# A change to a kernel

A Trainium2 kernel in raw Bass. Each change is traced through the code before it is run; then its result is given, and at the end why.

## The inputs

From the reference program:

~~~python
kernel_name = 'mk_decoder_preln_d2_seqx_r4_1bd807'
~~~

The reference program's inputs, by name, type and shape:

~~~text
x: float32 [8, 256, 256]
ctx_1024: float32 [8, 77, 256]
mask_1x1xSxS2_fk1: float32 [1, 1, 256, 77]
L0_attn_w_qkv: float32 [768, 256]
L0_attn_b_qkv: float32 [768]
L0_attn_qn_w: float32 [16]
L0_attn_kn_w: float32 [16]
L0_attn_w_proj: float32 [256, 256]
L0_attn_b_proj: float32 [256]
L0_xattn_Wq: float32 [256, 256]
L0_xattn_Wk: float32 [256, 256]
L0_xattn_Wv: float32 [256, 256]
L0_xattn_gq: float32 [16]
L0_xattn_bq: float32 [16]
L0_xattn_gk: float32 [16]
L0_xattn_bk: float32 [16]
L0_xattn_Wo: float32 [256, 256]
L0_xattn_bo: float32 [256]
L0_ffn_centroids: float32 [16, 256]
L0_ffn_expert_biases: float32 [16]
L0_ffn_Wr: float32 [16, 256, 256]
L0_ffn_br: float32 [16, 256]
L0_ffn_Ws: float32 [2, 256, 256]
L0_ffn_bs: float32 [2, 256]
L1_attn_Wq: float32 [256, 256]
L1_attn_bq: float32 [256]
L1_attn_Wk: float32 [256, 256]
L1_attn_bk: float32 [256]
L1_attn_Wv: float32 [256, 256]
L1_attn_bv: float32 [256]
L1_attn_Wo: float32 [256, 256]
L1_attn_bo: float32 [256]
L1_attn_head_mask: float32 [16]
L1_xattn_wq_w: float32 [256, 256]
L1_xattn_wq_b: float32 [256]
L1_xattn_wk_w: float32 [256, 256]
L1_xattn_wk_b: float32 [256]
L1_xattn_wv_w: float32 [256, 256]
L1_xattn_wv_b: float32 [256]
L1_xattn_dense_w: float32 [256, 256]
L1_xattn_dense_b: float32 [256]
L1_ffn_sim_matrix: float32 [256, 8]
L1_ffn_gates: float32 [8]
L1_ffn_q_proj: float32 [8, 256, 128]
L1_ffn_k_proj: float32 [8, 256, 128]
L1_ffn_v_proj: float32 [8, 256, 128]
L1_ffn_o_proj: float32 [8, 128, 256]
~~~

## The kernel

This version passes the check below. Parts that the changes do not touch are left out, as marked.

~~~python
import numpy as np
from contextlib import ExitStack, contextmanager
import concourse.bass as bass
from concourse import mybir
fp32 = mybir.dt.float32
bf16 = mybir.dt.bfloat16
ALU = mybir.AluOpType
ACT = mybir.ActivationFunctionType
AX = mybir.AxisListType
B, S, C = 8, 256, 256
SK = 77
H, DH = 16, 16
P = 128
T = B * S // P
PARTS = 6
# ... lines 16 to 27 left out
class Signal:
    def __init__(self, sem, per_batch, opening=0):
        self.sem = sem
        self.per_batch = per_batch
        self.opening = opening
    def after(self, b, n):
        value = b * self.per_batch + n + self.opening
        assert isinstance(value, int) or value.min_val > 0
        return value
# ... lines 37 to 46 left out
def at(i, n=1):
    if isinstance(i, int):
        return slice(i, i + n)
    return bass.ds(i, n)
def tokens(b, t, n=1):
    return at(2 * (0 if isinstance(b, int) and b == B else b) + t, n)
def self_attention(nc, shared, name, wqkv, bqkv, wo, qk_gain, wait_late=None, start_others=None, at_end=None):
    x = shared.x
    with ExitStack() as ctx:
# ... lines 56 to 75 left out
        parts = [sb(f"parts_{n}", [P, 2 * H, PARTS, DH], bf16) for n in "qk"]
# ... lines 77 to 91 left out
        def stack_rows(u, n):
            return stacks[u][1 - n // 4][0:PARTS * DH, 4 * (n % 4):4 * (n % 4) + 4, :]
# ... lines 94 to 139 left out
        def _(pool):
# ... lines 141 to 159 left out
            for u in range(2):
                nc.gpsimd.memset(stacks[u][1][PARTS * DH:P], 1.0).then_inc(ones_done.sem, 1)
# ... lines 162 to 175 left out
        def _(sp):
            def max_row(b, u):
                sp.wait_ge(max_t_done.sem, max_t_done.after(b, 1))
                for part in range(2):
                    row = PARTS * DH + part
# ... lines 181 to 188 left out
        def _(pe):
# ... lines 190 to 198 left out
            def project(b):
                pe.wait_ge(xn_t_done.sem, xn_t_done.after(b, 1))
                if isinstance(b, int) and b == 1:
# ... lines 202 to 213 left out
            def stack(b, u):
                for n in range(8):
# ... lines 216 to 220 left out
                    for h in range(4):
                        for t in range(2):
                            src = parts[which][:, t * H + 4 * (n % 4) + h].rearrange("p a d -> p (a d)")
                            last = nc.tensor.transpose(stack_bank(n)[0:PARTS * DH, h, t * P:(t + 1) * P], src, shared.ident_bf[:, :])
                    last.then_inc(stack_in_psum.sem, 1)
            def maxima(b, u, h):
# ... lines 227 to 234 left out
                for t in range(2):
                    last = nc.tensor.matmul(max_bank[h % 2][:, t, :], q[0:PARTS * DH, h, t * P:(t + 1) * P],
                                            k[0:PARTS * DH, h, :], start=True, stop=True)
# ... lines 238 to 244 left out
            def scores(b, u, p, left):
# ... lines 246 to 254 left out
                rows = PARTS * DH + 2
# ... lines 256 to 277 left out
            def main(b, u, steps, left=3):
                for p in steps:
# ... lines 280 to 283 left out
                    if p == 0 and not (isinstance(b, int) and b == 0):
# ... lines 285 to 289 left out
            def batch(b, u, left=3):
# ... lines 291 to 306 left out
                if left >= 1:
                    main(b + 1, 1 - u, FIRST_STEPS, min(3, B - 2 - b) if isinstance(b, int) else 3)
# ... lines 309 to 340 left out
        def _(act):
# ... lines 342 to 362 left out
            def even_stacks(b, u):
                for n in range(0, 8, 2):
                    act.wait_ge(stack_in_psum.sem, stack_in_psum.after(b, n + 1))
                    nc.scalar.activation(stack_rows(u, n), stack_bank(n)[0:PARTS * DH], ACT.Copy).then_inc(even_stack_done.sem, 1)
# ... lines 367 to 418 left out
        def _(dve):
# ... lines 420 to 462 left out
            def odd_stacks(b, u):
                for n in range(1, 8, 2):
                    dve.wait_ge(stack_in_psum.sem, stack_in_psum.after(b, n + 1))
                    nc.vector.tensor_copy(stack_rows(u, n), stack_bank(n)[0:PARTS * DH]).then_inc(odd_stack_done.sem, 1)
# ... lines 467 to 486 left out
            def main(b, u, steps, left=3):
                for p in steps:
# ... lines 489 to 500 left out
                    if p == 0 and not (isinstance(b, int) and b == 0):
# ... lines 502 to 510 left out
            def batch(b, u, left=3):
# ... lines 512 to 522 left out
                if left >= 1:
                    main(b + 1, 1 - u, FIRST_STEPS, min(3, B - 2 - b) if isinstance(b, int) else 3)
# ... lines 525 to 562 left out
def cross_attention(nc, shared, name, ctx_dram, wq, wkv, wo, bqkv=None, mask=None, gain=None, offset=None, at_end=None):
    x = shared.x
    masked = mask is not None
    with ExitStack() as ctx:
# ... lines 567 to 588 left out
        parts = [sb("parts_q", [P, 2 * H, PARTS, DH], bf16), sb("parts_k", [P, H, PARTS, DH], bf16)]
        q_stack = sb("q_stack", [PARTS * DH, H, S], bf16)
        k_stack = sb("k_stack", [PARTS * DH, H, SK], bf16)
# ... lines 592 to 600 left out
        ring = [ps(f"ring{n}", [P, 2, 2 * S]) for n in range(2)]
# ... lines 602 to 632 left out
        q_stack_in_psum = signal("q_stack_in_psum", 2)
        k_stack_done = signal("k_stack_done", 1)
        q_low_stack_done = signal("q_low_stack_done", 1)
        q_high_stack_done = signal("q_high_stack_done", 1)
# ... lines 637 to 650 left out
        qk_ready = qk_done if masked else normed
        n_qk_ready = 2 if masked else 1
# ... lines 653 to 666 left out
        def _(pool):
# ... lines 668 to 691 left out
            def batch(b, u, left=4):
                if masked:
# ... lines 694 to 698 left out
                if left >= 2:
                    split_rest(b + 2, u)
                    if not masked:
                        split_low(b + 2)
            for u in range(2):
                nc.gpsimd.memset(qk[u][:, 2 * H:3 * H, :], 0.0).then_inc(zeros_done.sem, 1)
                pool.wait_ge(zeros_done.sem, 2 * u + 1)
                nc.gpsimd.memset(v[u][:, :, DH:2 * DH], 1.0 if masked else 0.0).then_inc(zeros_done.sem, 1)
# ... lines 707 to 714 left out
            if not masked:
# ... lines 716 to 725 left out
        def _(pe):
# ... lines 727 to 751 left out
            def stack(b):
                pe.wait_ge(low_done.sem, low_done.after(b, 2))
                out = ring[0][:, :, :].bitcast(bf16)
                for h in range(H):
                    last = nc.tensor.transpose(out[0:PARTS * DH, h // 8, SK_PAD * (h % 8):SK_PAD * (h % 8) + SK],
                                               parts[1][0:SK, h].rearrange("p a d -> p (a d)"), shared.ident_bf[0:SK, 0:SK])
                last.then_inc(k_stack_in_psum.sem, 1)
                for half in range(2):
                    if half == 1:
                        pe.wait_ge(k_stack_done.sem, k_stack_done.after(b, 1))
                    out = ring[1 - half][:, :, :].bitcast(bf16)
                    for h in range(8):
                        for t in range(2):
                            last = nc.tensor.transpose(out[0:PARTS * DH, h // 4, S * (h % 4) + t * P:S * (h % 4) + (t + 1) * P],
                                                       parts[0][:, t * H + 8 * half + h].rearrange("p a d -> p (a d)"), shared.ident_bf[:, :])
                    last.then_inc(q_stack_in_psum.sem, 1)
            def stacks_ready(b):
                pe.wait_ge(k_stack_done.sem, k_stack_done.after(b, 1))
                pe.wait_ge(q_low_stack_done.sem, q_low_stack_done.after(b, 1))
                pe.wait_ge(q_high_stack_done.sem, q_high_stack_done.after(b, 1))
            def sigmoid_scores(b, n):
                if n >= 2:
                    pe.wait_ge(probs_done.sem, probs_done.after(b, n - 1))
                for h in range(4):
                    last = nc.tensor.matmul(ring[n % 2][0:SK, h // 2, S * (h % 2):S * (h % 2) + S], k_stack[:, 4 * n + h, :],
                                            q_stack[:, 4 * n + h, :], start=True, stop=True)
                last.then_inc(scores_in_psum.sem, 1)
            def softmax_scores(b, n):
# ... lines 780 to 784 left out
                for h in range(8):
                    last = nc.tensor.matmul(ring[n % 2][:, h // 4, P * (h % 4):P * (h % 4) + SK],
                                            q_stack[:, 8 * half + h, t * P:(t + 1) * P], k_stack[:, 8 * half + h, :],
                                            start=True, stop=True)
                last.then_inc(scores_in_psum.sem, 1)
            def transpose_probs(b, n):
# ... lines 791 to 797 left out
                for h in range(4):
                    for t in range(2):
                        last = nc.tensor.transpose(ring[1 - n % 2][0:SK, h // 2, S * (h % 2) + t * P:S * (h % 2) + (t + 1) * P],
# ... lines 801 to 818 left out
            scores = softmax_scores if masked else sigmoid_scores
# ... lines 820 to 822 left out
                scores(b, 1)
            def batch(b, u, left=4):
                if left >= 3:
                    transpose_xn(b + 3)
                scores(b, 2)
                if not masked:
                    weigh(b, u, 0)
                scores(b, 3)
                if not masked:
                    weigh(b, u, 1)
                if left >= 3:
                    keys(b + 3, 1 - u, b + 2)
                    queries(b + 3)
                if masked:
                    for n in range(4):
                        transpose_probs(b, n)
                        if n >= 1:
                            weigh(b, u, n - 1)
                    weigh(b, u, 3)
                else:
                    weigh(b, u, 2)
                    weigh(b, u, 3)
                if left >= 1:
                    pe.wait_ge(probs_done.sem, probs_done.after(b, 4))
                    stack(b + 1)
                if left >= 2:
                    values(b + 2, u, b + 2 + min(left - 2, 1))
                if not masked:
                    output(b)
                if left >= 1:
                    first_scores(b + 1)
                if masked:
                    output(b)
            for opened in (probs_done, x_done):
                pe.sem_inc(opened.sem, 1)
            keys(0, 0, 0)
            for b in range(2):
                transpose_xn(b)
                queries(b)
            values(0, 0, 0)
            keys(1, 1, 1)
            values(1, 1, 1)
            stack(0)
            if masked:
                first_scores(0)
            keys(2, 0, 2)
            transpose_xn(2)
            queries(2)
            pe.wait_ge(zeros_done.sem, 4)
            if not masked:
                first_scores(0)
            with pe.Fori(0, (B - 4) // 2) as pair:
                for u in range(2):
                    batch(pair * 2 + u, u)
            for b in range(B - 4, B):
                batch(b, b % 2, B - 1 - b)
        @block.scalar
        def _(act):
            def xn_transposed(b):
                act.wait_ge(xn_t_in_psum.sem, xn_t_in_psum.after(b, 1))
                nc.scalar.activation(xn_t[:, :, :], q_bank[:, :, :], ACT.Copy).then_inc(xn_t_done.sem, 1)
            def projected(b, u):
                act.wait_ge(q_in_psum.sem, q_in_psum.after(b, 1))
                if not (isinstance(b, int) and b < 2):
                    act.wait_ge(rest_done.sem, rest_done.after(b - 1, 0))
                nc.scalar.activation(qk[u][:, 0:2 * H, :], q_bank[:, :, :].rearrange("p t (h d) -> p (t h) d", d=DH), ACT.Copy)\
                    .then_inc(qk_done.sem, 1)
                act.wait_ge(k_in_psum.sem, k_in_psum.after(b, 1))
                nc.scalar.activation(qk[u][0:SK, 2 * H:3 * H, :], kv_bank[0:SK, 0:C].rearrange("p (h d) -> p h d", d=DH), ACT.Copy)\
                    .then_inc(qk_done.sem, 1)
            def square(b, u):
                act.wait_ge(centred.sem, centred.after(b, 1))
                nc.scalar.activation(qk_sq[:, :, :], qk[u][:, :, :], ACT.Square).then_inc(sq_done.sem, 1)
            def head_rs_of(b):
                act.wait_ge(ss_done.sem, ss_done.after(b, 1))
                act.wait_ge(scaled.sem, scaled.after(b, 0))
                wait_apart(act)
                nc.scalar.preload_act_table_set(LN_EXP_TABLES)
                nc.scalar.activation(head_ln[:, :], head_ss[:, :], ACT.Ln, bias=shared.ln_eps[:, :], scale=1.0 / DH).then_inc(ln_done.sem, 1)
                act.wait_ge(ln_done.sem, ln_done.after(b, 1))
                nc.scalar.activation(head_rs[:, :], head_ln[:, :], ACT.Exp, scale=-0.5).then_inc(head_rs_done.sem, 1)
            def high(b, u):
                act.wait_ge(qk_ready.sem, qk_ready.after(b, n_qk_ready))
                for n in range(2):
                    first = (0, 2)[n]
                    heads = (2 * H, H)[n]
                    nc.scalar.activation(parts[n][:, :, first:first + 3, :], qk[u][:, HEADS_OF[n]].unsqueeze(2).broadcast_to([P, heads, 3, DH]),
                                         ACT.Copy).then_inc(high_done.sem, 1)
            def stack_k(b):
# ... lines 912 to 918 stand in the diff
            def sigmoids(b, which):
                for n in which:
                    act.wait_ge(scores_in_psum.sem, scores_in_psum.after(b, n + 1))
                    nc.scalar.activation(probs[:, 4 * n:4 * n + 4, :], ring[n % 2][0:SK].rearrange("p a (h s) -> p (a h) s", s=S),
                                         ACT.Sigmoid, scale=SCALE).then_inc(probs_done.sem, 1)
            def copy_attn(b):
                for pair in range(2):
                    act.wait_ge(attn_in_psum.sem, attn_in_psum.after(b, 2 * pair + 2))
                    nc.scalar.activation(attn[:, pair], work_bank[pair][:, :, :], ACT.Identity, bias=shared.bias_row[:, :]).then_inc(attn_done.sem, 1)
            def exponentials(b, n):
                t, half = n % 2, n // 2
                heads = slice(8 * half, 8 * half + 8)
                act.wait_ge(shifted_done.sem, shifted_done.after(b, n + 1))
                nc.scalar.activation(exps[:, t, heads, :], shifted[:, t, heads, :], ACT.Exp).then_inc(exps_done.sem, 1)
            def copy_probs(b, n):
                act.wait_ge(probs_in_psum.sem, probs_in_psum.after(b, n + 1))
                nc.scalar.activation(probs[:, 4 * n:4 * n + 4, :], ring[1 - n % 2][0:SK].rearrange("p a (h s) -> p (a h) s", s=S),
                                     ACT.Copy).then_inc(probs_done.sem, 1)
            def reciprocal(b, pair):
                act.wait_ge(den_done.sem, den_done.after(b, pair + 1))
                nc.scalar.activation(log_den[:, pair], den[:, pair], ACT.Ln).then_inc(log_done.sem, 1)
                act.wait_ge(log_done.sem, log_done.after(b, pair + 1))
                nc.scalar.activation(den[:, pair], log_den[:, pair], ACT.Exp, scale=-1.0).then_inc(recip_done.sem, 1)
            def batch(b, u, left=4):
# ... lines 943 to 951 stand in the diff
                        stack_k(b + 1)
                    reciprocal(b, 1)
                else:
                    if left >= 2:
                        head_rs_of(b + 2)
                    sigmoids(b, (0, 1))
                    if left >= 3:
                        xn_transposed(b + 3)
                    sigmoids(b, (2, 3))
                    if left >= 3:
                        projected(b + 3, 1 - u)
                    copy_attn(b)
                    if left >= 3:
# ... lines 965 to 972 stand in the diff
            xn_transposed(0)
            if masked:
                high(0, 0)
                xn_transposed(1)
            else:
                projected(0, 0)
                xn_transposed(1)
                square(0, 0)
                head_rs_of(0)
                projected(1, 1)
                high(0, 0)
# ... lines 984 to 990 stand in the diff
            if not masked:
                xn_transposed(2)
                projected(2, 0)
                square(2, 0)
            with act.Fori(0, (B - 4) // 2) as pair:
                for u in range(2):
                    batch(pair * 2 + u, u)
            for b in range(B - 4, B):
                batch(b, b % 2, B - 1 - b)
        @block.vector
        def _(dve):
            def moments(b):
                for t in range(2):
                    nc.vector.bn_stats(stats[:, t], x[:, tokens(b, t), :]).then_inc(stats_done.sem, 1)
                for t in range(2):
                    dve.wait_ge(stats_done.sem, stats_done.after(b, t + 1))
                    wait_apart(dve)
                    nc.vector.bn_aggr(mean_var[:, t], stats[:, t]).then_inc(moments_done.sem, 1)
            def normalise(b):
                dve.wait_ge(rstd_done.sem, rstd_done.after(b, 1))
                dve.wait_ge(moments_done.sem, moments_done.after(b, 2))
                dve.wait_ge(xn_t_in_psum.sem, xn_t_in_psum.after(b, 0))
                for t in range(2):
                    nc.vector.tensor_scalar(xn[:, t], x[:, tokens(b, t), :], mean_var[:, t, 0:1], rstd[:, t:t + 1],
                                            ALU.subtract, ALU.mult).then_inc(xn_done.sem, 1)
            def values(b, u):
                dve.wait_ge(v_in_psum.sem, v_in_psum.after(b, 1))
                v_src = kv_bank[0:SK, C:2 * C].rearrange("p (h d) -> p h d", d=DH)
                if masked:
                    nc.vector.tensor_tensor(v[u][:, :, 0:DH], v_src, bqkv[0:SK, 2 * C:3 * C].rearrange("p (h d) -> p h d", d=DH), ALU.add)\
                        .then_inc(v_done.sem, 1)
                else:
                    nc.vector.tensor_copy(v[u][:, :, 0:DH], v_src).then_inc(v_done.sem, 1)
            def projected(b, u):
                dve.wait_ge(k_in_psum.sem, k_in_psum.after(b, 1))
                if not (isinstance(b, int) and b < 2):
                    dve.wait_ge(rest_done.sem, rest_done.after(b - 1, 0))
                nc.vector.tensor_tensor(qk[u][0:SK, 2 * H:3 * H, :], kv_bank[0:SK, 0:C].rearrange("p (h d) -> p h d", d=DH),
                                        bqkv[0:SK, C:2 * C].rearrange("p (h d) -> p h d", d=DH), ALU.add).then_inc(qk_done.sem, 1)
                dve.wait_ge(q_in_psum.sem, q_in_psum.after(b, 1))
                nc.vector.tensor_tensor(qk[u][:, 0:2 * H, :].rearrange("p (t h) d -> p t (h d)", t=2), q_bank[:, :, :],
                                        bqkv[:, 0:C].unsqueeze(1).broadcast_to([P, 2, C]), ALU.add).then_inc(qk_done.sem, 1)
            def centre(b, u):
                dve.wait_ge(qk_done.sem, qk_done.after(b, 2))
                nc.vector.tensor_reduce(head_sum[:, :], qk[u][:, :, :], AX.X, ALU.add).then_inc(sum_done.sem, 1)
                dve.wait_ge(sum_done.sem, sum_done.after(b, 1))
                nc.vector.scalar_tensor_tensor(qk[u][:, :, :], head_sum[:, :].unsqueeze(2).broadcast_to([P, 3 * H, DH]), -1.0 / DH,
                                               qk[u][:, :, :], ALU.mult, ALU.add).then_inc(centred.sem, 1)
            def sum_squares(b):
                dve.wait_ge(sq_done.sem, sq_done.after(b, 1))
                nc.vector.tensor_reduce(head_ss[:, :], qk_sq[:, :, :], AX.X, ALU.add).then_inc(ss_done.sem, 1)
            def head_norm(b, u):
                dve.wait_ge(head_rs_done.sem, head_rs_done.after(b, 1))
                nc.vector.tensor_tensor(qk[u][:, :, :], qk[u][:, :, :], head_rs[:, :].unsqueeze(2).broadcast_to([P, 3 * H, DH]), ALU.mult)\
                    .then_inc(scaled.sem, 1)
                qk_t = qk[u][:, :, :].rearrange("p (t h) d -> p t h d", t=3)
                for before, op, what, after in ((scaled, ALU.mult, gain, gained), (gained, ALU.add, offset, normed)):
                    dve.wait_ge(before.sem, before.after(b, 1))
                    nc.vector.tensor_tensor(qk_t, qk_t, what[:, :, :].unsqueeze(2).broadcast_to([P, 3, H, DH]), op).then_inc(after.sem, 1)
            def middle(b):
                for n in range(2):
                    dve.wait_ge(rest_done.sem, rest_done.after(b, n + 1))
                    first, step = ((3, 2), (0, 5))[n]
                    heads = (2 * H, H)[n]
                    nc.vector.tensor_copy(parts[n][:, :, first:6:step, :], rest[:, HEADS_OF[n]].unsqueeze(2).broadcast_to([P, heads, 2, DH]))\
                        .then_inc(middle_done.sem, 1)
            def stack_q(b):
# ... lines 1058 to 1063 stand in the diff
                dve.wait_ge(scores_in_psum.sem, scores_in_psum.after(b, n + 1))
                src = ring[n % 2][:, :, :].rearrange("p a (h s) -> p (a h) s", s=P)[:, :, 0:SK]
                nc.vector.scalar_tensor_tensor(masked_scores[:, t, heads, :], src, SCALE, mask[:, t, :].unsqueeze(1).broadcast_to([P, 8, SK]),
                                               ALU.mult, ALU.add).then_inc(masked_done.sem, 1)
                dve.wait_ge(masked_done.sem, masked_done.after(b, n + 1))
                nc.vector.tensor_reduce(neg_max[:, t, heads], masked_scores[:, t, heads, :], AX.X, ALU.max, negate=True).then_inc(max_done.sem, 1)
            def divide(b, pair):
                dve.wait_ge(recip_done.sem, recip_done.after(b, pair + 1))
                nc.vector.tensor_tensor(attn[:, pair], work_bank[pair][:, :, :], den[:, pair], ALU.mult).then_inc(attn_done.sem, 1)
            def denominator(b, pair):
                dve.wait_ge(attn_in_psum.sem, attn_in_psum.after(b, 2 * pair + 2))
                wait_apart(dve)
                nc.vector.stream_shuffle(den[:, pair], work_bank[pair][:, :, :], [DH] * 32).then_inc(den_done.sem, 1)
            def residual(b):
                dve.wait_ge(out_in_psum.sem, out_in_psum.after(b, 1))
                xb = x[:, at(2 * b, 2), :]
                nc.vector.tensor_tensor(xb, work_bank[0][:, :, :], xb, ALU.add).then_inc(x_done.sem, 1)
            def batch(b, u, left=4):
                if masked:
                    mask_scores(b, 2)
                    mask_scores(b, 3)
                    if left >= 1:
                        middle(b + 1)
                    if left >= 4 or b + 4 == B:
                        moments(b + 4)
                    if left >= 3:
                        projected(b + 3, 1 - u)
                    if left >= 4 or b + 4 == B:
                        normalise(b + 4)
                    denominator(b, 0)
                    denominator(b, 1)
                    divide(b, 0)
                else:
                    if left >= 2:
                        head_norm(b + 2, u)
                    if left >= 4 or b + 4 == B:
                        moments(b + 4)
                    if left >= 3:
                        centre(b + 3, 1 - u)
                    if left >= 4 or b + 4 == B:
                        normalise(b + 4)
                    if left >= 3:
                        sum_squares(b + 3)
                if left >= 1:
                    stack_q(b + 1)
                if masked:
                    divide(b, 1)
                if left >= 2:
                    values(b + 2, u)
                if masked and left >= 1:
                    mask_scores(b + 1, 0)
                    mask_scores(b + 1, 1)
                residual(b)
                if not masked and left >= 2:
                    middle(b + 2)
            for done in (stats_done, moments_done, xn_done):
                dve.sem_inc(done.sem, 2)
            moments(1)
            normalise(1)
            dve.wait_ge(zeros_done.sem, 4)
            if masked:
                projected(0, 0)
                middle(0)
                values(0, 0)
                projected(1, 1)
                values(1, 1)
            else:
                centre(0, 0)
                sum_squares(0)
                values(0, 0)
                head_norm(0, 0)
                centre(1, 1)
                middle(0)
                values(1, 1)
                sum_squares(1)
            moments(2)
            if not masked:
                head_norm(1, 1)
            normalise(2)
            stack_q(0)
            if masked:
# ... lines 1145 to 1152 left out
            if not masked:
# ... lines 1154 to 1159 left out
def shared_and_routed_experts(nc, shared, name, centroids, bias, wr, ws, wb):
    x = shared.x
    with ExitStack() as ctx:
# ... lines 1163 to 1244 left out
        def _(pe):
# ... lines 1246 to 1272 left out
            def experts(b, u, n):
# ... lines 1274 to 1276 left out
                elif not (isinstance(b, int) and b == 0):
# ... lines 1278 to 1404 left out
def attention_of_experts(nc, shared, name, sim, gate, wq, wk, wv, wo, causal):
    x = shared.x
    with ExitStack() as ctx:
# ... lines 1408 to 1711 left out
        def _(act):
# ... lines 1713 to 1728 left out
            def exponentials(b):
                for t, tiles in enumerate(TILES_OF):
                    act.wait_ge(max_done.sem, max_done.after(b, t + 1))
                    nc.scalar.activation(exps[:, tiles, :], scores[:, tiles, :], ACT.Exp, bias=neg_max[:, t:t + 1],
                                         accum_out=total[:, t:t + 1]).then_inc(exps_done.sem, 1)
# ... lines 1734 to 1753 left out
            def batch(b, left=2):
                exponentials(b)
# ... lines 1756 to 1785 left out
        def _(dve):
# ... lines 1787 to 1840 left out
            def mask_inputs(b, u, n):
                dve.wait_ge(mask_in_psum.sem, mask_in_psum.after(b, n + 1))
                if n == 0 and not (isinstance(b, int) and b < 2):
# ... lines 1844 to 2171 left out
~~~

## The check

Each version is built for the chip and then run in the instruction-level simulator with its race detector on. The run must end, and the outputs must be finite and agree with the reference within bounds. A version can fail by a data race, a semaphore race, a deadlock, NaN or inf, wrong values, a read of memory that it has not written, or a refusal by the build. The simulator fills memory that was never written with NaN and refuses most reads of bytes that still belong to an earlier tile.

## Change 1, to the kernel above

~~~diff
--- before.py
+++ after.py
@@ -912,7 +912,7 @@
                 act.wait_ge(k_stack_in_psum.sem, k_stack_in_psum.after(b, 1))
                 src = ring[0][:, :, :].bitcast(bf16)[0:PARTS * DH].rearrange("p a (h s) -> p (a h) s", s=SK_PAD)
                 nc.scalar.activation(k_stack[:, :, :], src[:, :, 0:SK], ACT.Copy).then_inc(k_stack_done.sem, 1)
-            def stack_q(b):
+            def stack_high_q(b):
                 act.wait_ge(q_stack_in_psum.sem, q_stack_in_psum.after(b, 2))
                 nc.scalar.activation(q_stack[:, 8:16, :], ring[0][:, :, :].bitcast(bf16)[0:PARTS * DH].rearrange("p a (h s) -> p (a h) s", s=S),
                                      ACT.Copy).then_inc(q_high_stack_done.sem, 1)
@@ -943,9 +943,11 @@
                 if masked:
                     if left >= 3:
                         xn_transposed(b + 3)
-                    for n in range(4):
+                    for n in range(3):
                         exponentials(b, n)
-                    for n in range(4):
+                    copy_probs(b, 0)
+                    exponentials(b, 3)
+                    for n in range(1, 4):
                         copy_probs(b, n)
                     reciprocal(b, 0)
                     if left >= 1:
@@ -965,8 +967,8 @@
                         square(b + 3, 1 - u)
                     if left >= 1:
                         stack_k(b + 1)
-                if left >= 1:
-                    stack_q(b + 1)
+                    if left >= 1:
+                        stack_high_q(b + 1)
                 if left >= 2:
                     high(b + 2, u)
             act.wait_ge(zeros_done.sem, 4)
@@ -984,7 +986,8 @@
                 square(1, 1)
                 head_rs_of(1)
             stack_k(0)
-            stack_q(0)
+            if not masked:
+                stack_high_q(0)
             if masked:
                 xn_transposed(2)
             high(1, 1)
@@ -1058,6 +1061,10 @@
                 dve.wait_ge(q_stack_in_psum.sem, q_stack_in_psum.after(b, 1))
                 nc.vector.tensor_copy(q_stack[:, 0:8, :], ring[1][:, :, :].bitcast(bf16)[0:PARTS * DH].rearrange("p a (h s) -> p (a h) s", s=S))\
                     .then_inc(q_low_stack_done.sem, 1)
+                if masked:
+                    dve.wait_ge(q_stack_in_psum.sem, q_stack_in_psum.after(b, 2))
+                    nc.vector.tensor_copy(q_stack[:, 8:16, :], ring[0][:, :, :].bitcast(bf16)[0:PARTS * DH].rearrange("p a (h s) -> p (a h) s", s=S))\
+                        .then_inc(q_high_stack_done.sem, 1)
             def mask_scores(b, n):
                 t, half = n % 2, n // 2
                 heads = slice(8 * half, 8 * half + 8)
~~~

### Trace

1. The diff, hunk by hunk.
 - ACT `stack_q` is renamed `stack_high_q`. It reads `ring[0]`, writes `q_stack[:, 8:16]` and increments `q_high_stack_done`.
 - ACT `batch`, masked arm: the order becomes exponentials 0, 1, 2, `copy_probs` 0, exponentials 3, `copy_probs` 1, 2, 3. It touches `exps`, `probs`, `ring`, `exps_done` and `probs_done`.
 - ACT `batch`, tail: the high-half copy moves inside the `else:` arm, so the masked ACT queue loses it, together with its wait on `q_stack_in_psum`.
 - ACT prologue: `stack_high_q(0)` runs only if not masked.
 - DVE `stack_q`: if masked, it gains a wait for `q_stack_in_psum.after(b, 2)` and a `tensor_copy` of `ring[0]` to `q_stack[:, 8:16]`, which increments `q_high_stack_done`.

2. Rename. The unmasked calls are `stack_high_q(b + 1)` in the else arm under `left >= 1`, and `stack_high_q(0)` in the prologue. The order for unmasked stays `stack_k(b+1)`, high half, `high(b+2)`. That path is unchanged.

3. Reordered exponentials. Can `copy_probs(b, 0)` before `exponentials(b, 3)` deadlock? It waits `probs_in_psum.after(b, 1)`, which `transpose_probs(b, 0)` should supply. That transpose takes heads 0 to 3 for t = 0 and 1. `exponentials` maps n = 0 to (t 0, heads 0:8) and n = 1 to (t 1, heads 0:8), so two exponentials are enough for the data. The actual wait counts of `transpose_probs` are in lines 791 to 797, which are left out; a count above 3 for n = 0 would hang. Nothing printed shows one.

4. Before that transpose, PE runs `keys(b+3)` and `queries(b+3)`. `xn_transposed(b + 3)` is first in the ACT batch, and DVE's `projected(b + 3)` follows `mask_scores(b, 3)`. No printed line there needs exponential 3.

5. Data of the reorder. `exponentials(b, 3)` writes `exps[:, 1, 8:16]` while transposes for heads 4 to 7 may be reading heads below 8: disjoint bytes. The previous batch's reads of heads 8 to 15 ended before `copy_probs(b-1, 3)` passed its wait for `probs_in_psum` 4. `copy_probs(b, 0)` overwrites `probs` heads 0 to 3, last read by `weigh(b-1, 0)`, which PE issued earlier than `transpose_probs(b, 0)`; the Trainium skill (TensorE page) states that matmuls complete in program order, so the `probs_in_psum` wait covers it.

6. New DVE copy, legality and shapes. The source is PSUM read as bf16, which VectorE may do; the destination is SBUF, one PSUM input. Both sides are 96 partitions, 8 heads, 256 columns: `ring[0]` holds 2 x 512 fp32, that is 2 x 1024 bf16, rearranged to 8 x 256. PE's half 1 writes `ring[1 - 1]` = `ring[0]` with heads 8 to 15. The bytes match.

7. Does the high copy read before PE finishes? `dve.wait_ge(..., q_stack_in_psum.after(b, 2))` matches the second of the two increments in PE `stack`. Closed for the read.

8. WAR on `q_stack[:, 8:16]`: `softmax_scores(b, 2)` and `(b, 3)` read it, and PE issues them before `stack(b + 1)`. With in-order completion, value 2 of batch b+1 implies that they are finished. `stacks_ready` waits for `q_high_stack_done`, now incremented once per batch by DVE in masked mode: prologue `stack_q(0)` plus one per batch with `left >= 1`, a total of 8 for 8 batches. Only one engine increments it per mode.

9. Does the DVE wait close a cycle? DVE in batch b does `denominator` 0 and 1, `divide(b, 0)`, then `stack_q(b + 1)`. Value 2 needs PE half 1, which waits `k_stack_done.after(b+1, 1)` from ACT's `stack_k(b + 1)`. ACT reaches it after `reciprocal(b, 0)`, which waits `den_done` 1, already issued by DVE. `reciprocal(b, 1)` needs `den_done` 2, also issued before `stack_q`. `divide(b, 1)` and `values(b + 2)` come after, and PE's `values(b + 2)` comes after `stack(b + 1)`. On the printed lines there is no cycle.

10. Waits that left with the removed ACT block. Formerly ACT executed `act.wait_ge(q_stack_in_psum.sem, q_stack_in_psum.after(b, 2))` for b+1 immediately before `high(b + 2, u)`. What did it protect? `high` writes `parts[n][:, :, first:first + 3, :]` for n = 0 (q) and n = 1 (k). `parts` is a single pair: `sb("parts_q", ...)` and `sb("parts_k", ...)`, with no index by u. PE `stack(b + 1)` reads `parts[0][:, t * H + 8 * half + h]` with all six parts of each head. So `high(b + 2)` must follow both q halves of `stack(b + 1)`.

11. Which order is left in masked mode? `high` has one wait, `qk_ready`, which is `qk_done` with `n_qk_ready = 2`. For b+2 it is met by DVE's `projected(b + 2)`, issued in batch b-1 (or in PE and DVE work outside `stack(b + 1)`), so it says nothing about `stack(b + 1)`.

12. ACT's other late waits, batch b = 0, left = 4:
 - `stack_k(1)` waits `k_stack_in_psum` for batch 1, raised after the `parts[1]` transposes and before any q transpose. This protects `parts[1]` only.
 - `reciprocal(0, 1)` waits `den_done` 2, which DVE gives from `attn_in_psum` 4, that is `weigh(0, 3)`, before `stack(1)` on PE. Its second wait, `log_done`, is ACT's own.
 - `xn_transposed(3)` was at the start of the batch.
 None of these implies the end of the q transposes.

13. Concrete interleaving for b = 0. PE half 1 of `stack(1)` cannot start until `k_stack_done` of batch 1, raised by `stack_k(1)` on ACT. After it, PE reads `parts[0]` for heads 8 to 15, both t, in 16 transposes, while ACT goes through two small activations of `reciprocal(0, 1)` and then into `high(2, 0)`, which writes `parts[0][:, :, 0:3, :]` for all 32 rows. No semaphore lies between them. The same holds for b = 1 to 5 (`left >= 2`).

14. Could the prologue race too? `high(1, 1)` now follows `xn_transposed(2)` in masked mode, which waits for PE's `transpose_xn(2)`, issued after `stack(0)`. In-order PE completion closes the prologue. The steady batch has no such line.

15. Other writers of `parts`: DVE's `middle(b + 2)` runs in batch b+1, after `stack_q(b + 1)` with its value-2 wait, so it stays ordered. Pool's masked low split is in left-out lines; ACT's `high` itself waits on nothing from Pool.

16. Weighing. The sure fault is the unordered ACT write of `parts[0]` in `high(b + 2)` against PE reads in `stack(b + 1)`, first in masked batch 0. Wrong values could follow from it, but the race detector would report the missing order. The hang possibility in step 3 has no printed support. Whether the masked path is called is in lines left out, though both modes are written for use. The forecast is a data race.

Verdict before the run: it fails with a data race (chance of passing: 6 in 100).

### Result

The version failed with a data race.

~~~text
RaceCondition: Single-core race (core 0)
WRITE(x1_parts_q) without proper synchronization with prior op READ(x1_parts_q) which is PE instruction #4285, but this WRITE is only synchronized with PE instructions through #4284.
Prior Instruction I-9186 :  PE Matmult out=[dt.bfloat16@x1_ring1_set:[[2048, 96], [1, 128]]] in=[dt.bfloat16@ident_bf_set:[[128, 128], [1, 128]], dt.bfloat16@x1_parts_q_set:[[3072, 128], [1, 96]]] start_tensor_calc=True stop_tensor_calc=True is_transpose=True tile_size=(128, 128) tile_position=(0, 0) 
Current Instruction I-10134 : ACT Activation wait:S[x1_qk_done]>=R[Activation_tmp_10131] out=[dt.bfloat16@x1_parts_q_set:[[3072, 128], [96, 32], [1, 48]]] in=[dt.float32@x1_qk0_set:[[768, 128], [16, 32], [0, 3], [1, 16]], 0, 1, 0] func=ActivationFunctionType.Copy  update:S[x1_high_done]++1
~~~

## Trying a fix

Steps 10 to 13 found it: the ACT write of x1_parts_q from x1_qk0 (I-10134) is `high`. PE #4285 (I-9186) transposes into ring1, so it belongs to `stack` half 0; ACT is ordered only through PE #4284. The moved `stack_high_q` call took the covering wait.

~~~diff
--- before.py
+++ after.py
@@ -971,4 +971,6 @@
                         stack_high_q(b + 1)
                 if left >= 2:
+                    if masked:
+                        act.wait_ge(q_stack_in_psum.sem, q_stack_in_psum.after(b + 1, 2))
                     high(b + 2, u)
             act.wait_ge(zeros_done.sem, 4)
~~~

Value 2 of batch b + 1 comes after both q halves, so `high` follows every read of `parts[0]`. PE half 1 needs only `stack_k(b + 1)`, which ACT issues earlier, so no cycle arises. The wait counts increments of PE alone, all in queue order. The prologue is held by `xn_transposed(2)`. The remaining risk is an order in left-out lines that the ACT high copy used to supply; the restored wait covers most of that. Chance of passing: 89 in 100.

The patched version passed the check.

The run confirms that the added wait closes the race, with no deadlock in the simulator; the patched version was not run on a chip. It cures the fault, with the order that ACT had before the change, and gives up only the unsafe overlap of `high` with the q transposes. DVE keeps the high copy. The forecast's "PE half 1 needs only `stack_k(b + 1)`" is false: `stack` first waits for `low_done`, and `batch` for `probs_done` 4. ACT issues `copy_probs(b, 3)` earlier in the batch, but the masked increments of `low_done` stand in left-out lines, so for them the absence of a cycle rests on the run alone.

## Why change 1 failed

When one engine refills a single buffer that another reads, the refill must be ordered after the last read, by a wait of its own or by one that already implies it. The Trainium skill's overview states that engines run in parallel and synchronize only through semaphores, so a chip could also transpose overwritten parts (not run).

Before the change, ACT's `stack_q(b + 1)` waited for value 2 of `q_stack_in_psum` just before `high(b + 2, u)`. That wait guarded the copy's source and also the buffer written next.

The trace in hindsight. The forecast was right. Step 10 decided it by listing the wait that left with the ACT block, and steps 11 to 13 showed that no remaining wait replaces it. Step 13 illustrated the race with half 1, while the reported read is in half 0, which step 12 already covers. Step 3 rested on the left-out counts in `transpose_probs`; the patched version keeps the reordered exponentials and passes, so that hang does not occur in the simulator. The pass also supports steps 8 and 9 on the DVE copy. Step 16's doubt whether the masked path runs is settled by the failure itself: ACT waits on `qk_done` in `high` only in masked mode.

To carry over. When an instruction and its wait leave an engine's queue, list what that engine still does after that point and check whether the removed wait also ordered any of it, here the refill of a single source buffer that the transposes still read.
